# Sparse path: the three bf16 pieces of the per-node source score held in one tensor, expanded by one matmul per edge chunk, and summed on the Vector engine

A Trainium2 kernel in raw Bass, reviewed for correctness before it was run.

## The reference

~~~python
import numpy as np
import jax
import jax.numpy as jnp
def _softmax(x, axis=-1):
    return jax.nn.softmax(x, axis=axis)
def _gelu(x):
    return jax.nn.gelu(x, approximate=True)
def _silu(x):
    return jax.nn.silu(x)
def _sigmoid(x):
    return jax.nn.sigmoid(x)
def _layernorm(x, axis=-1, eps=1e-5):
    m = jnp.mean(x, axis=axis, keepdims=True)
    v = jnp.var(x, axis=axis, keepdims=True)
    return (x - m) / jnp.sqrt(v + eps)
def _scatter_add(tgt, idx, src, axis=0):
    return tgt.at[idx].add(src)
def _segment_sum(src, seg, n):
    return jax.ops.segment_sum(src, seg, n)
kernel_name = 'mk_adj_preln_d4_adj_256_5be0ea'
def setup_inputs(seed: int = 0):
    np.random.seed(seed)
    _w = jnp.asarray
    def _rec_inputs():
        import jax
        import jax.numpy as jnp
        _gk = jax.random.key(seed)
        x = -0.000929 + 1 * jax.random.normal(jax.random.fold_in(_gk, 1), (4096, 256), jnp.float32)
        _a = jax.random.bernoulli(jax.random.fold_in(_gk, 2), 0.000976562, (4096, 4096))
        _a = jnp.logical_or(_a, jnp.swapaxes(_a, -1, -2))
        _a = jnp.logical_or(_a, jnp.eye(4096, dtype=bool))
        adj = _a.astype(jnp.int32)
        return x, adj
    x, adj = _rec_inputs()
    def _L0_gnn_setup():
        import jax, jax.numpy as jnp
        import numpy as np
        N, IN_DIM, OUT_DIM, HEADS = (4096, 256, 256, 4)
        HEAD_DIM = OUT_DIM // HEADS
        key = jax.random.key(seed)
        k1, k2, k3, k4 = jax.random.split(key, 4)
        h = jax.random.normal(k1, (N, IN_DIM), dtype=jnp.float32)
        adj = jax.random.randint(k2, (N, N), 0, 2).astype(jnp.int32)
        idx = jnp.arange(N)
        adj = adj.at[idx, idx].set(1)
        W = jax.random.normal(k3, (IN_DIM, OUT_DIM), dtype=jnp.float32) / np.sqrt(IN_DIM).astype(np.float32)
        a = jax.random.normal(k4, (HEADS, 2 * HEAD_DIM), dtype=jnp.float32) * 0.1
        return {'h': h, 'adj': adj, 'W': W, 'a': a}
    _L0_gnn_all = _L0_gnn_setup()
    _L0_gnn_in = {k: v for k, v in _L0_gnn_all.items() if k in ('W', 'a', )}
    del _L0_gnn_all
    def _L1_gnn_setup():
        import jax, jax.numpy as jnp
        import numpy as np
        NEG_INF = -9000000000000000.0
        key = jax.random.key(seed)
        k1, k2, k3, k4 = jax.random.split(key, 4)
        N, F = (8192, 256)
        node = jax.random.normal(k1, (N, F), dtype=jnp.float32)
        adj = jax.random.randint(k2, (N, N), 0, 2, dtype=jnp.int32)
        W = jax.random.normal(k3, (F, F), dtype=jnp.float32) * (1.0 / np.sqrt(F))
        a = jax.random.normal(k4, (2 * F, 1), dtype=jnp.float32) * (1.0 / np.sqrt(F))
        return {'node': node, 'adj': adj, 'W': W, 'a': a}
    _L1_gnn_all = _L1_gnn_setup()
    _L1_gnn_in = {k: v for k, v in _L1_gnn_all.items() if k in ('W', 'a', )}
    del _L1_gnn_all
    def _L2_gnn_setup():
        import jax, jax.numpy as jnp
        import numpy as np
        IN_FEATURES = 256
        OUT_FEATURES = 256
        HEADS = 4
        F_HEAD = OUT_FEATURES // HEADS
        N = 4096
        key = jax.random.key(seed)
        k_adj, k_in, k_w, k_phi = jax.random.split(key, 4)
        adj = jax.random.randint(k_adj, (N, N), 0, 2, dtype=jnp.int32)
        x = jax.random.normal(k_in, (N, IN_FEATURES), dtype=jnp.float32)
        lim_w = float(np.sqrt(6.0 / (IN_FEATURES + F_HEAD)))
        weights = jax.random.uniform(k_w, (HEADS, IN_FEATURES, F_HEAD), jnp.float32, -lim_w, lim_w)
        biases = jnp.zeros((HEADS, F_HEAD), jnp.float32)
        lim_p = float(np.sqrt(6.0 / (2 * F_HEAD + 1)))
        phis = jax.random.uniform(k_phi, (HEADS, 2 * F_HEAD, 1), jnp.float32, -lim_p, lim_p)
        return {'adj': adj, 'input': x, 'weights': weights, 'biases': biases, 'phis': phis}
    _L2_gnn_all = _L2_gnn_setup()
    _L2_gnn_in = {k: v for k, v in _L2_gnn_all.items() if k in ('weights', 'biases', 'phis', )}
    del _L2_gnn_all
    def _L3_gnn_setup():
        import jax, jax.numpy as jnp
        import numpy as np
        NHEAD = 4
        HEAD_DIM = 64
        def _split_heads(t):
            N = t.shape[0]
            return t.reshape(N, NHEAD, HEAD_DIM).transpose(1, 0, 2)
        key = jax.random.key(seed)
        ks = jax.random.split(key, 8)
        N, D = (8192, 256)
        s = 1.0 / np.sqrt(D)
        return {'x': jax.random.normal(ks[0], (N, D), dtype=jnp.float32), 'edge': jax.random.randint(ks[1], (N, N), 0, 2, dtype=jnp.int32), 'Wq': jax.random.normal(ks[2], (D, D), dtype=jnp.float32) * s, 'bq': jax.random.normal(ks[3], (D,), dtype=jnp.float32) * 0.01, 'Wk': jax.random.normal(ks[4], (D, D), dtype=jnp.float32) * s, 'bk': jax.random.normal(ks[5], (D,), dtype=jnp.float32) * 0.01, 'Wv': jax.random.normal(ks[6], (D, D), dtype=jnp.float32) * s, 'bv': jax.random.normal(ks[7], (D,), dtype=jnp.float32) * 0.01}
    _L3_gnn_all = _L3_gnn_setup()
    _L3_gnn_in = {k: v for k, v in _L3_gnn_all.items() if k in ('Wq', 'bq', 'Wk', 'bk', 'Wv', 'bv', )}
    del _L3_gnn_all
    return {
        "x": x,
        "adj": adj,
        "L0_gnn_W": _L0_gnn_in["W"],
        "L0_gnn_a": _L0_gnn_in["a"],
        "L1_gnn_W": _L1_gnn_in["W"],
        "L1_gnn_a": _L1_gnn_in["a"],
        "L2_gnn_weights": _L2_gnn_in["weights"],
        "L2_gnn_biases": _L2_gnn_in["biases"],
        "L2_gnn_phis": _L2_gnn_in["phis"],
        "L3_gnn_Wq": _L3_gnn_in["Wq"],
        "L3_gnn_bq": _L3_gnn_in["bq"],
        "L3_gnn_Wk": _L3_gnn_in["Wk"],
        "L3_gnn_bk": _L3_gnn_in["bk"],
        "L3_gnn_Wv": _L3_gnn_in["Wv"],
        "L3_gnn_bv": _L3_gnn_in["bv"],
    }
def reference(x, adj, L0_gnn_W, L0_gnn_a, L1_gnn_W, L1_gnn_a, L2_gnn_weights, L2_gnn_biases, L2_gnn_phis, L3_gnn_Wq, L3_gnn_bq, L3_gnn_Wk, L3_gnn_bk, L3_gnn_Wv, L3_gnn_bv):
    import jax
    import jax.numpy as jnp
    def _L0_gnn_ref(h, adj, W, a):
        import jax, jax.numpy as jnp
        import numpy as np
        N, IN_DIM, OUT_DIM, HEADS = (4096, 256, 256, 4)
        HEAD_DIM = OUT_DIM // HEADS
        n = h.shape[0]
        heads, two_d = a.shape
        d = two_d // 2
        Wh = (h @ W).reshape(n, heads, d)
        s_i = jnp.einsum('nhd,hd->nh', Wh, a[:, :d])
        s_j = jnp.einsum('nhd,hd->nh', Wh, a[:, d:])
        e = s_i[:, None, :] + s_j[None, :, :]
        e = jax.nn.leaky_relu(e, negative_slope=0.2)
        e = jnp.where((adj == 0)[:, :, None], -jnp.inf, e)
        alpha = jax.nn.softmax(e, axis=1)
        out = jnp.einsum('ijh,jhd->ihd', alpha, Wh).reshape(n, heads * d)
        return jax.nn.elu(out)
    def _L1_gnn_ref(node, adj, W, a):
        import jax, jax.numpy as jnp
        import numpy as np
        NEG_INF = -9000000000000000.0
        h = node @ W
        Fdim = W.shape[0]
        s1 = h @ a[:Fdim, 0]
        s2 = h @ a[Fdim:, 0]
        e = jax.nn.leaky_relu(s1[:, None] + s2[None, :], negative_slope=0.01)
        e = jnp.where(adj > 0, e, jnp.float32(NEG_INF))
        att = jax.nn.softmax(e, axis=1)
        return h + att @ node
    def _L2_gnn_ref(adj, input, weights, biases, phis):
        import jax, jax.numpy as jnp
        import numpy as np
        IN_FEATURES = 256
        OUT_FEATURES = 256
        HEADS = 4
        F_HEAD = OUT_FEATURES // HEADS
        N = 4096
        x_prime = jnp.einsum('nd,hdf->hnf', input, weights) + biases[:, None, :]
        phi_src = phis[:, :F_HEAD, 0]
        phi_dst = phis[:, F_HEAD:, 0]
        s_src = jnp.einsum('hnf,hf->hn', x_prime, phi_src)
        s_dst = jnp.einsum('hnf,hf->hn', x_prime, phi_dst)
        S = s_src[:, :, None] + s_dst[:, None, :]
        S = jax.nn.leaky_relu(S, negative_slope=0.2)
        mask = adj.astype(jnp.float32) + jnp.eye(N, dtype=jnp.float32) > 0
        S_masked = jnp.where(mask[None, :, :], S, jnp.float32(-1000000000.0))
        attention = jax.nn.softmax(S_masked, axis=-1)
        h = jnp.einsum('hij,hjf->hif', attention, x_prime)
        h_concat = jnp.transpose(h, (1, 0, 2)).reshape(N, HEADS * F_HEAD)
        return h_concat
    def _L3_gnn_ref(x, edge, Wq, bq, Wk, bk, Wv, bv):
        import jax, jax.numpy as jnp
        import numpy as np
        NHEAD = 4
        HEAD_DIM = 64
        def _split_heads(t):
            N = t.shape[0]
            return t.reshape(N, NHEAD, HEAD_DIM).transpose(1, 0, 2)
        q = _split_heads(x @ Wq + bq)
        k = _split_heads(x @ Wk + bk)
        v = _split_heads(x @ Wv + bv)
        mask = (edge.T.astype(jnp.float32) - 1.0) * 10000.0
        scores = jnp.einsum('hnd,hmd->hnm', q, k) / np.sqrt(HEAD_DIM)
        scores = scores + mask[None, :, :]
        attn = jax.nn.softmax(scores, axis=-1)
        ctx = jnp.einsum('hnm,hmd->hnd', attn, v)
        return ctx.transpose(1, 0, 2).reshape(x.shape[0], NHEAD * HEAD_DIM)
    h = jnp.maximum(_layernorm(x, axis=-1), 0.0)
    x = x + _L0_gnn_ref(h, adj, L0_gnn_W, L0_gnn_a)
    h = jnp.maximum(_layernorm(x, axis=-1), 0.0)
    x = x + _L1_gnn_ref(h, adj, L1_gnn_W, L1_gnn_a)
    h = jnp.maximum(_layernorm(x, axis=-1), 0.0)
    x = x + _L2_gnn_ref(adj, h, L2_gnn_weights, L2_gnn_biases, L2_gnn_phis)
    h = jnp.maximum(_layernorm(x, axis=-1), 0.0)
    x = x + _L3_gnn_ref(h, adj, L3_gnn_Wq, L3_gnn_bq, L3_gnn_Wk, L3_gnn_bk, L3_gnn_Wv, L3_gnn_bv)
    return x
_drawn_inputs = setup_inputs
def setup_inputs(seed=0):
    import zlib
    import numpy as np
    out = dict(_drawn_inputs(seed))
    spreads = {'L2_gnn_biases': (0.0, 0.1)}
    factors = {'L3_gnn_bq': 64.0, 'L3_gnn_bk': 64.0, 'L3_gnn_bv': 8.0}
    for name, (base, spread) in spreads.items():
        noise = np.random.default_rng([zlib.crc32(name.encode()), seed]).standard_normal(out[name].shape)
        drawn = base * np.exp(spread * noise) if base else spread * noise
        out[name] = jnp.asarray(drawn.astype(out[name].dtype))
    for name, factor in factors.items():
        out[name] = (out[name] * factor).astype(out[name].dtype)
    return out
~~~

## The kernel before

This version passed the check below.

Parts that the change does not touch are left out, as marked.

~~~python
import concourse.bass as bass
from concourse import mybir
from contextlib import ExitStack
F32 = mybir.dt.float32
BF16 = mybir.dt.bfloat16
FP8 = mybir.dt.float8e4
I32 = mybir.dt.int32
I16 = mybir.dt.int16
ALU = mybir.AluOpType
ACT = mybir.ActivationFunctionType
AX = mybir.AxisListType.X
P = 128
N = 4096
D = 256
T = N // P
SLOTS = 24
KT = 10
EC = KT * P
FW = 1296
EPS = 1e-5
SEG = -1e38
HC = 6
HE = HC * P
HW = HE + 8
QB = (0, 6)
RATE = (1, 1, 2, 1)
EARLY = 60
GW = D + 8
REACH = 4900.0
ENGINES = ("sync", "gpsimd", "scalar", "vector", "tensor")
# ... lines 31 to 38 left out
LAYERS = [Layer(0, 4, 0.2, 1e30), Layer(1, 1, 0.01, 9e15), Layer(2, 4, 0.2, 1e9), Layer(3, 4, None, None)]
# ... lines 40 to 74 left out
class Dense:
    def __init__(self, nc, ctx, io, sems):
        self.nc, self.io, self.sems = nc, io, sems
        self.phases = []
        sb = lambda n, s, d=F32: ctx.enter_context(nc.sbuf_tensor("d_" + n, s, d))
        dr = lambda n, s: nc.dram_tensor("d_" + n, s, F32).ap()
# ... lines 81 to 130 left out
    def load(self, out, src):
        self.step("scalar", lambda e, i=None: e.dma_start(out, src(i) if callable(src) else src,
                                                       allow_slow_non_contiguous=True), dma=True)
    def store(self, dst, src):
        self.step("scalar", lambda e, i=None: e.dma_start(dst(i) if callable(dst) else dst, src,
                                                       allow_slow_non_contiguous=True), dma=True)
    def rows(self, dram):
        return lambda i: dram[bass.ds(i * P, P), :]
    def weights(self, L):
# ... lines 140 to 144 left out
        for s in (1, 0):
# ... lines 146 to 149 left out
            self.step("vector", lambda e, i=None, dst=dst: e.tensor_reduce(
                wx[:, :, dst:dst + H], self.c16[:, 0:2 * D].rearrange("p (k h d) -> p k h d", k=2, h=H), AX, ALU.add))
            if L.n == 2:
                self.step("vector", lambda e, i=None, s=s: e.tensor_tensor(
                    self.c16[0:1, 0:D], bx[0:1, 0:D], ab[0:1, s, :], ALU.mult))
                self.step("vector", lambda e, i=None, dst=dst: e.tensor_reduce(
                    bx[0:1, dst:dst + H], self.c16[0:1, 0:D].rearrange("p (h d) -> p h d", h=H), AX, ALU.add))
    def prologue(self, L, ps):
        st, x, h, pr = self.st, self.x, self.h, self.pr
        H = L.heads
# ... lines 160 to 173 left out
        for a, b, k in parts:
            def project(e, i, a=a, b=b, k=k):
# ... lines 176 to 178 left out
                if L.n >= 2:
                    m = e.matmul(ps[k][:, 0:b - a], self.one[0:1, :], self.bx[0:1, a:b], start=False, stop=True)
                return m
            self.step("tensor", project)
# ... lines 183 to 198 left out
    def attend(self, L, ps):
# ... lines 200 to 207 left out
        V = lambda fn: self.step("vector", fn)
# ... lines 209 to 226 left out
        for h in range(H):
            if L.n == 3:
                r = 64 * (h % 2)
                for g in range(8):
                    self.step("tensor", lambda e, i, g=g, r=r, h=h: e.matmul(
                        ps[1][:], self.qT[r:r + 64, h // 2, :], self.kt[r:r + 64, h // 2, 512 * g:512 * g + 512],
                        start=True, stop=True))
                    V(lambda e, i, g=g: e.scalar_tensor_tensor(
                        c16[:, 512 * g:512 * g + 512], ps[1][:], 0.125, mk[:, 512 * g:512 * g + 512], ALU.mult, ALU.add))
            else:
# ... lines 237 to 239 left out
                V(lambda e, i: e.tensor_tensor(c16[:], c16[:], mk[:], ALU.add))
            V(lambda e, i: e.reduce_max(st[:, 0:1], c16[:], AX))
            V(lambda e, i: e.tensor_scalar(st[:, 1:2], st[:, 0:1], -1.0, None, ALU.mult))
            self.step("scalar", lambda e, i: e.activation(c16[:], c16[:], ACT.Exp, bias=st[:, 1:2], accum_out=st[:, 2:3]))
# ... lines 244 to 266 left out
    def build(self, ps):
# ... lines 268 to 273 left out
        self.step("gpsimd", lambda e, i=None: e.iota(self.c16[:, 0:T], [[P, T]], base=0, channel_multiplier=1,
                                                     allow_small_or_imprecise_dtypes=True))
        self.store(self.rd, self.c16[:, 0:T])
        self.step("gpsimd", lambda e, i=None: e.iota(self.cols[:], [[1, N]], base=0, channel_multiplier=0,
                                                     allow_small_or_imprecise_dtypes=True))
        self.end(1)
        for L in LAYERS:
# ... lines 281 to 285 left out
def load_weights(L, io, wx, ab, bx, load):
    if L.n == 3:
        for j, w in enumerate("qkv"):
            load(wx[:, :, D * j:D * j + D], io["W" + w].rearrange("(k p) n -> p k n", p=P))
            load(bx[0:1, D * j:D * j + D], io["b" + w].unsqueeze(0))
        return
    if L.n == 2:
        for k in range(2):
            load(wx[:, k, 0:D].rearrange("p (h f) -> p h f", h=4),
                 io["weights"][:, P * k:P * k + P, :].rearrange("h p f -> p h f"))
        load(bx[0:1, 0:D], io["biases"].rearrange("h f -> (h f)").unsqueeze(0))
    else:
        load(wx[:, :, 0:D], io[f"W{L.n}"].rearrange("(k p) n -> p k n", p=P))
    for s in range(2):
        if L.n == 0:
            v = io["a0"][:, 64 * s:64 * s + 64]
        elif L.n == 1:
            v = io["a1"][D * s:D * s + D, :].rearrange("n o -> o n")
        else:
            v = io["phis"][:, 64 * s:64 * s + 64, :].rearrange("h d o -> h (d o)")
        load(ab[:, s, :].rearrange("p (h d) -> p h d", h=L.heads), v.partition_broadcast(P))
class Sparse:
    def __init__(self, nc, ctx, io, ps):
        self.nc, self.io, self.ps = nc, io, ps
        self.Q = Queues()
        sem = lambda n: Sem(ctx.enter_context(nc.semaphore("s_" + n)))
        self.sv, self.ss, self.sp, self.sg = sem("v"), sem("s"), sem("p"), sem("g")
        self.s_adj = [sem(f"adj{n}") for n in range(3)]
        self.s_x = [sem(f"x{n}") for n in range(8)]
        self.s_w = sem("w")
        self.s_lst, self.s_sym = sem("lst"), sem("sym")
        self.s_flag = sem("flag")
        self.s_seg = sem("seg")
        self.s_d0 = [sem("d00"), sem("d01")]
        self.s_tab = [sem("tab0"), sem("tab1")]
        self.s_qst = [sem("qs0"), sem("qs1")]
        self.s_qld = [sem("ql0"), sem("ql1")]
        self.s_gat = [sem(f"gat{n}") for n in range(8)]
        self.s_out = sem("out")
        dr = lambda n, s, d=F32: nc.dram_tensor("s_" + n, s, d).ap()
        self.flag_d, self.sym_d = dr("flag", [1, 1], I32), dr("sym", [1, 1], I32)
        self.seg_d = dr("segments", [T, FW], BF16)
        self.tab_d = [dr(f"tab{L.n}", [N, L.row]) for L in LAYERS]
        self.q_d = dr("q", [N, 3 * D], BF16)
        def sb(n, s, d=F32, c=ctx):
            return c.enter_context(nc.sbuf_tensor("s_" + n, s, d))
        self.ident, self.iota1 = sb("ident", [P, P]), sb("iota1", [P, P])
        self.ones, self.identb = sb("ones", [P, P]), sb("identb", [P, P], BF16)
        self.xs = sb("xs", [P, T, D])
        self.ST = sb("ST", [P, T, EC], FP8)
        ji = sb("ji", [P, T * SLOTS])
        self.lst = ji[:].rearrange("p (t s) -> p t s", t=T)
        self.irel, self.idx = (ji[:, T * KT * n:T * KT * (n + 1)].rearrange("p (t k) -> p t k", t=T) for n in range(2))
        self.idx = self.idx.bitcast(I32)
        self.wx, self.bx = sb("wx", [P, 2, 3 * D + 8]), sb("bx", [1, 3 * D + 8])
        self.bs, self.onesb = sb("bs", [3, 3 * D], BF16), sb("onesb", [3, P], BF16)
        self.tb = sb("tb", [P, 4 * 264])
        self.hb = sb("hb", [P, 2, D])
        self.hT = sb("hT", [P, 2, 2, P])
        self.stat = sb("stat", [P, 64])
        self.si = [sb(f"si{n}", [P, T, 4], BF16) for n in range(3)]
        self.sr = sb("sr", [P, 16])
        self.tmp = sb("tmp", [P, 3, 512])
        self.qs = sb("qs", [P, 2, 3 * D], BF16)
        with ExitStack() as own:
            s2 = lambda n, s, d=F32: sb(n, s, d, own)
            self.adj, self.ks = s2("adj", [P, 3, N], I32), s2("ks", [P, 2, N], I32)
            self.key, self.junk = s2("key", [P, N], I32), s2("junk", [P, N], mybir.dt.uint8)
            self.deg = s2("deg", [P, T])
            early = self.qs[:].rearrange("p b n -> p (b n)").bitcast(F32)
            self.cand = early[:, 0:256].rearrange("p (c n) -> p c n", c=2)
            self.cand2 = early[:, 256:384]
            self.lst16 = early[:, 0:T * SLOTS // 2]
            self.met = self.qs[:].rearrange("p b n -> p (b n)")[:, 0:40 * SLOTS]
            self.small = early[:, 480:736].rearrange("p (s t) -> p s t", s=8)
        with ExitStack() as own:
            s2 = lambda n, s, d=F32: sb(n, s, d, own)
            s2("early", [P, EARLY * LAYERS[0].row])
            self.rh = [s2("rh0", [P, T, 26], BF16), s2("rh1", [P, T, 26], BF16)]
            self.kk, self.jv = s2("kk", [P, 40]), s2("jv", [P, 40])
            self.eix, self.i24 = s2("eix", [P, KT]), s2("i24", [P, SLOTS])
            u = s2("u", [P, 2 * EC + T * 26 + 40 * 24 + 16])
            self.iotaE = u[:, 0:EC]
            self.sgn = u[:, EC:2 * EC].bitcast(BF16).rearrange("p (b n) -> p b n", b=2)
            self.rl = u[:, 2 * EC:2 * EC + T * 26].rearrange("p (t s) -> p t s", t=T)
            self.eq = u[:, 2 * EC + T * 26:2 * EC + T * 26 + 960].rearrange("p (c s) -> p c s", c=40)
            self.irt, self.seg, self.segb = u[0:T, 0:EC], u[0:T, EC:EC + FW], u[0:T, EC + FW:EC + FW + FW // 2].bitcast(BF16)
        with ExitStack() as own:
            s2 = lambda n, s, d=F32: sb(n, s, d, own)
            self.gb = s2("gb", [P, 80 * 272])
            self.S = s2("S", [P, 2, 4, P])
            self.F = s2("F", [32, HE])
            self.d0 = s2("d0", [32, 2, HW], BF16)
            self.pw = s2("pw", [P, 2, 40])
            self.sc, self.sc2 = s2("sc", [P, 160]), s2("sc2", [P, 192])
            self.y = s2("y", [P, D])
            self.em = s2("em", [P, D])
            self.rc = s2("rc", [P, 2, 4])
            self.own, self.hit = s2("own", [P, 2, 40]), s2("hit", [P, 40])
            self.missed = s2("missed", [P, 16])
            self.qr = s2("qr", [P, D])
    def V(self, fn, *w):
        return self.Q.put("vector", fn, *w, (self.sv, self.sv.n - 1), sem=self.sv)
    def S_(self, fn, *w):
        return self.Q.put("scalar", fn, *w, (self.ss, self.ss.n - 1), sem=self.ss)
    def PE(self, fn, *w):
        return self.Q.put("tensor", fn, *w, sem=self.sp)
    def G(self, fn, *w):
        return self.Q.put("gpsimd", fn, *w, sem=self.sg)
    def dma(self, sem, out, src, *w, eng="sync"):
        return self.Q.put(eng, lambda e: e.dma_start(out, src, allow_slow_non_contiguous=True), *w, sem=sem, by=16)
    def bank(self, b, a=0, n=512):
        return self.ps[:, 512 * b + a:512 * b + a + n]
    def constants(self):
        ident, ones, iota1 = self.ident, self.ones, self.iota1
        a = self.G(lambda e: e.memset(ident[:], 0.0))
        self.t_ident = self.G(lambda e: e.affine_select(
            out=ident[:], in_=ident[:], compare_op=ALU.not_equal, fill=1.0, base=0, pattern=[[-1, P]],
            channel_multiplier=1), a)
        self.t_ones = self.G(lambda e: e.memset(ones[:], 1.0))
        self.t_iota1 = self.G(lambda e: e.iota(iota1[:], [[1, P]], base=1, channel_multiplier=0,
                                               allow_small_or_imprecise_dtypes=True))
        self.t_key = self.G(lambda e: e.iota(self.key[:], [[1, N]], base=1, channel_multiplier=0))
        self.S_(lambda e: e.activation(self.onesb[:], ones[0:3, :], ACT.Copy), self.t_ones)
# ... lines 410 to 414 left out
    def weights(self, L, *free):
# ... lines 416 to 418 left out
        H = L.heads
# ... lines 420 to 422 left out
        if L.n != 3:
            for s in (1, 0):
                dst = D + (H if s == 0 else 0)
                a = self.V(lambda e, s=s: e.tensor_tensor(prod, wx[:, :, 0:D], wide(ab[:, s, :], 1, 2), ALU.mult), t)
                t = self.V(lambda e, dst=dst: e.tensor_reduce(
                    wx[:, :, dst:dst + H], prod.rearrange("p k (h d) -> p k h d", h=H), AX, ALU.add), a)
                if L.n == 2:
                    a = self.V(lambda e, s=s: e.tensor_tensor(prod[0:1, 0, :], bx[0:1, 0:D], ab[0:1, s, :], ALU.mult), t)
                    t = self.V(lambda e, dst=dst: e.tensor_reduce(
                        bx[0:1, dst:dst + H], prod[0:1, 0, :].rearrange("p (h d) -> p h d", h=H), AX, ALU.add), a)
        if L.n == 3:
            b = bx[0:1, 0:3 * D]
# ... lines 435 to 443 left out
    def find(self, filler):
        adj, ks, key = self.adj, self.ks, self.key
        F = 3328
# ... lines 447 to 478 left out
    def bound(self, loads):
# ... lines 480 to 486 left out
        V, S_ = self.V, self.S_
# ... lines 488 to 494 left out
        g = self.stat[0:1, 56:60]
        v = V(lambda e: e.tensor_reduce(g, b[:, 0:D].rearrange("p (h d) -> p h d", h=4), AX, ALU.add), v)
        v = V(lambda e: e.reduce_max(self.stat[0:1, 60:61], g, AX), v)
        self.t_bound = V(lambda e: e.tensor_scalar(self.stat[0:1, 61:62], self.stat[0:1, 60:61], 8.0 * REACH, None,
                                                   ALU.is_le), v)
# ... lines 500 to 510 left out
    def decide(self):
# ... lines 512 to 518 left out
        tri = self.G(lambda e: e.affine_select(out=up, in_=self.ones[:], compare_op=ALU.is_gt, fill=0.0, base=0,
                                               pattern=[[1, P]], channel_multiplier=-1), self.t_ones, self.t_w)
        rowk = self.G(lambda e: e.iota(rk, [[P, T]], base=1, channel_multiplier=1, allow_small_or_imprecise_dtypes=True))
        V = self.V
        a = V(lambda e: e.tensor_scalar(flat, lst[:], 0.0, None, ALU.is_gt), self.t_lst, self.t_deg)
        a = V(lambda e: e.tensor_reduce(sm[:, 1, :], flat, AX, ALU.add), a)
        b = V(lambda e: e.tensor_tensor(flat, lst[:], wide(rk, 2, SLOTS), ALU.is_equal), a, rowk)
        b = V(lambda e: e.tensor_reduce(sm[:, 2, :], flat, AX, ALU.add), b)
        off = self.PE(lambda e: last_of(
            e.matmul(self.bank(0, 0, T), up, deg[:], start=True, stop=True),
            e.matmul(self.bank(0, T, T), self.ones[:], deg[:], start=True, stop=True)), tri, self.t_deg)
        c = V(lambda e: e.tensor_tensor(sm[:, 3, :], sm[:, 1, :], deg[:], ALU.is_equal), a)
        d = V(lambda e: e.tensor_scalar(sm[:, 4, :], self.bank(0, T, T), float(EC), None, ALU.is_le), off)
        self.t_off = V(lambda e: e.tensor_copy(sm[:, 5, :], self.bank(0, 0, T)), off)
        d = V(lambda e: e.tensor_tensor(sm[:, 3, :], sm[:, 3, :], sm[:, 4, :], ALU.add), c, d)
        d = V(lambda e: e.tensor_tensor(sm[:, 3, :], sm[:, 3, :], sm[:, 2, :], ALU.add), d, b)
        d = V(lambda e: e.reduce_sum(self.stat[:, 63:64], sm[:, 3, :], AX), d)
        d = V(lambda e: e.tensor_tensor(self.stat[0:1, 63:64], self.stat[0:1, 63:64], self.stat[0:1, 61:62], ALU.add),
              d, self.t_bound)
        p = self.PE(lambda e: e.matmul(self.bank(0, 64, 1)[0:1, :], self.stat[:, 63:64], self.ones[:, 0:1], start=True,
                                       stop=True), d, self.t_off)
        self.flag = self.adj[0:1, 1, 0:1]
        f = V(lambda e: e.tensor_scalar(self.flag, self.bank(0, 64, 1)[0:1, :], float(3 * N + 1), None, ALU.is_equal), p)
        self.t_flag = self.dma(self.s_flag, self.flag_d, self.flag, f)
    def edges(self, filler=None):
        sm, lst, rl, rh, ST = self.small, self.lst, self.rl, self.rh, self.ST
        V, ps = self.V, self.ps
        t_e = self.G(lambda e: e.iota(self.iotaE, [[1, EC]], base=0, channel_multiplier=0,
                                      allow_small_or_imprecise_dtypes=True), self.t_flag)
        t_c = self.G(lambda e: last_of(
            e.iota(self.eix[:], [[P, KT]], base=0, channel_multiplier=1, allow_small_or_imprecise_dtypes=True),
            e.iota(self.i24[:], [[1, SLOTS]], base=0, channel_multiplier=0, allow_small_or_imprecise_dtypes=True),
            e.iota(rl[:, :, 25:26], [[0, T]], base=1, channel_multiplier=1, allow_small_or_imprecise_dtypes=True)))
        self.t_own = self.G(lambda e: e.iota(self.own[:, 0, :].rearrange("p (t k) -> p t k", t=4), [[P, 4], [0, KT]], base=0,
                                             channel_multiplier=0, allow_small_or_imprecise_dtypes=True), self.t_flag)
        t_end = V(lambda e: e.tensor_tensor(sm[:, 6, :], sm[:, 5, :], self.deg[:], ALU.add), self.t_off)
        t_beg = V(lambda e: e.tensor_scalar(sm[:, 7, :], sm[:, 5, :], -1.0, 0.5, ALU.mult, ALU.add), t_end)
# ... lines 556 to 560 left out
        for t in range(T):
            g = self.S_(lambda e, t=t: e.activation(self.sgn[:, t % 2, :], self.iotaE, ACT.Sign,
                                                    bias=sm[:, 7, t:t + 1]), t_e, t_beg, st[t - 2] if t > 1 else None)
            st.append(V(lambda e, t=t: e.scalar_tensor_tensor(ST[:, t, :], self.iotaE, sm[:, 6, t:t + 1],
                                                              self.sgn[:, t % 2, :], ALU.is_lt, ALU.is_equal,
                                                              saturate=False), g))
        used = [None, None]
        self.t_idx = []
        for g in range(8):
            h = g % 2
            for j in range(4):
                t = 4 * g + j
                def rows(e, t=t, j=j, h=h):
                    for k in range(KT):
                        for s in range(2):
                            m = e.matmul(self.bank(4 * h + j, 26 * k, 26), ST[:, t, P * k:P * k + P], rh[s][:, t, :],
                                         start=(s == 0), stop=(s == 1))
                    return m
                pe = self.PE(rows, st[t], t_rh, used[h])
            B = ps[:, 2048 * h:2048 * h + 2048].rearrange("p (j n) -> p j n", j=4)[:, :, 0:260].rearrange(
                "p j (k s) -> p j k s", k=KT)
            kk4 = self.kk[:].rearrange("p (j k) -> p j k", j=4)
            eq4 = self.eq[:].rearrange("p (j k) s -> p j k s", j=4)
            a = V(lambda e, B=B, kk4=kk4: e.tensor_tensor(kk4, wide(self.eix[:], 1, 4), B[:, :, :, 24], ALU.subtract), pe)
            b = V(lambda e, B=B, g=g: e.tensor_copy(self.irel[:, 4 * g:4 * g + 4, :], B[:, :, :, 25]))
            a = V(lambda e: e.tensor_tensor(self.eq[:], wide(self.i24[:], 1, 40), wide(self.kk[:], 2, SLOTS),
                                            ALU.is_equal), a)
            a = V(lambda e, B=B, eq4=eq4: e.tensor_tensor(eq4, eq4, B[:, :, :, 0:24], ALU.mult), a)
            used[h] = a
            a = V(lambda e: e.tensor_reduce(self.jv[:], self.eq[:], AX, ALU.add), a)
            t_idx = V(lambda e, g=g: e.tensor_scalar(self.idx[:, 4 * g:4 * g + 4, :].rearrange("p t k -> p (t k)"),
                                                     self.jv[:], -1.0, 0.0, ALU.add, ALU.max), a)
            self.t_idx.append(t_idx)
        def back(e):
            for k in range(KT):
                m = e.transpose(ps[0:T, P * k:P * k + P], self.irel[:, :, k], self.ident[:])
            return m
# ... lines 598 to 607 left out
    def tables(self, L, q0, m, w=()):
        V, S_, PE, ps, st = self.V, self.S_, self.PE, self.ps, self.stat
        xs, tb, hb, hT, wx = self.xs, self.tb, self.hb, self.hT, self.wx
        H = L.heads
# ... lines 612 to 646 left out
        def projected(j, hd, cp):
            t = q0 + j
            b = t % 2
            def proj(out, a, c, bias):
                def run(e):
                    for k in range(2):
                        x = e.matmul(out, hT[:, b, k, :], wx[:, k, a:c], start=(k == 0), stop=(k == 1 and not bias))
                    if L.n == 3:
                        x = e.matmul(out, self.onesb[:], self.bs[:, a:c], start=False, stop=True)
                    elif bias:
                        x = e.matmul(out, self.ones[0:1, :], self.bx[0:1, a:c], start=False, stop=True)
                    return x
                return run
            if L.n == 3:
                kv, qp = self.bank(7), self.bank(0, 0, D)
                pk = PE(proj(kv, D, 3 * D, True), cp, self.t_w, f.get(("bank", 7)), self.t_ones)
                pq = PE(proj(qp, 0, D, True), f.get(("bank", 0)))
                f[f"hT{b}"] = f["wx"] = pq
                yield
# ... lines 666 to 713 left out
        src = tbq[:, 0:m, D + H:D + 2 * H]
        si, r = self.si, self.sr[:, 0:m * H].rearrange("p (j h) -> p j h", j=m)
        a = V(lambda e: e.tensor_copy(si[0][:, sl, 0:H], src), s1, *[f.get("si")])
        yield
        a = V(lambda e: e.tensor_tensor(r, src, si[0][:, sl, 0:H], ALU.subtract), a)
        yield
        a = V(lambda e: e.tensor_copy(si[1][:, sl, 0:H], r), a)
        yield
        a = V(lambda e: e.tensor_tensor(si[2][:, sl, 0:H], r, si[1][:, sl, 0:H], ALU.subtract), a)
        f["tb"] = d
        f["tbv"] = a
# ... lines 725 to 727 left out
    def rows(self, L, t, n=1):
        at, size = t % L.ring, KT * L.row
        return self.gb[:, at * size:(at + n) * size]
    def gather(self, L, t):
        gb, W, slot = self.rows(L, t), L.row, t % L.ring
        for k in range(KT):
            c = slot * KT + k
            waits = self.t_tab + [self.t_lst16] if t < L.ring else []
            if k == 0:
# ... lines 737 to 739 left out
            self.t_got[t] = self.Q.put("gpsimd", lambda e, k=k: e.indirect_dma_start(
                gb[:, W * k:W * k + W], None, self.tab_d[L.n],
                bass.IndirectOffsetOnAxis(ap=self.idx[:, t, k:k + 1], axis=0)),
                self.t_idx[t // 4], *waits, sem=self.s_gat[slot], by=16)
    def segments(self, L, n, t0, G):
        b, H = n % 2, L.heads
        for half in range(2):
            d = self.dma(self.s_d0[b], self.d0[half * G * H:(half + 1) * G * H, b, :],
                         wide(self.seg_d[t0:t0 + G, 512 * half:512 * half + HW], 1, H), self.t_seg,
                         self.free.get(f"d0{b}"))
        return [self.t_got[t] for t in range(t0, t0 + G)], d
    def scores(self, L, n, t0, G, tok):
        V, S_, PE, ps = self.V, self.S_, self.PE, self.ps
        b, H = n % 2, L.heads
        GH = G * H
        f = self.free
        got, d0t = tok
        W = L.row
        g4 = self.rows(L, t0, G).rearrange("p (t k w) -> p t k w", t=G, k=KT)
        sc = self.sc[:, 0:KT * GH].rearrange("p (k t h) -> p k t h", k=KT, t=G)
        raw = self.sc[:, 0:KT * GH].rearrange("p (k n) -> p k n", k=KT)
        twice = self.sc2[:, 0:2 * HC * GH].rearrange("p (k s n) -> p k s n", k=HC, s=2)
        pcol = slice(D - 4, D) if L.n == 3 else slice(D, D + H)
        pv = g4[:, :, :, pcol].rearrange("p t k h -> p k t h")
        if L.n == 3:
            for t in range(G):
                def expand(c, t=t):
                    def run(e):
                        for i in range(2):
                            k = 2 * c + i
                            for s in range(3):
                                m = e.matmul(self.bank(QB[c % 2], D * i, D), self.ST[:, t0 + t, P * k:P * k + P],
                                             self.qs[:, (t0 + t) % 2, D * s:D * s + D], start=(s == 0), stop=(s == 2))
                        return m
                    return PE(run, self.t_ql[t0 + t], f.get(("bank", QB[c % 2])))
                def part(c):
                    return self.tmp[:, c % 3, :].rearrange("p (k d) -> p k d", k=2)
                def total(c, v, t=t):
                    return V(lambda e: e.tensor_reduce(
                        sc[:, 2 * c:2 * c + 2, t, :], part(c).rearrange("p k (h d) -> p k h d", h=4), AX, ALU.add), v,
                        f.get("sc"))
                ex = [expand(0), expand(1)]
                v = []
                for c in range(5):
                    v.append(V(lambda e, t=t, c=c: e.tensor_tensor(
                        part(c), self.bank(QB[c % 2]).rearrange("p (k d) -> p k d", k=2), g4[:, t, 2 * c:2 * c + 2, 0:D],
                        ALU.mult), ex[c], got[t]))
                    f["bank", QB[c % 2]] = v[c]
                    if c + 2 < 5:
                        ex.append(expand(c + 2))
                    if c:
                        total(c - 1, v[c - 1])
                    yield
                a, pe = total(4, v[4]), ex[-1]
                self.query(t0 + t + 2, pe)
            for s in range(2):
                c = S_(lambda e, s=s: e.activation(twice[:, :, s, :], raw[:, 4 * s:4 * s + HC, :], ACT.Copy), a,
                       f.get("twice"))
            f["sc"] = a = c
        else:
            sx = self.bank(3, 0, KT * GH)
            def expand(e):
                for t in range(G):
                    for k in range(KT):
                        o = k * GH + t * H
                        for s in range(3):
                            m = e.matmul(sx[:, o:o + H], self.ST[:, t0 + t, P * k:P * k + P],
                                         self.si[s][:, t0 + t, 0:H], start=(s == 0), stop=(s == 2))
                return m
            pe = PE(expand, self.t_si_all, f.get(("bank", 2)))
            f["si"] = pe
            a = V(lambda e: e.tensor_tensor(sc, sx.rearrange("p (k t h) -> p k t h", k=KT, t=G), pv, ALU.add), pe, *got,
                  f.get("sc"))
            f["bank", 2] = a
            yield
            for s in range(2):
                a = V(lambda e, s=s: e.scalar_tensor_tensor(twice[:, :, s, :], raw[:, 4 * s:4 * s + HC, :], L.slope,
                                                            raw[:, 4 * s:4 * s + HC, :], ALU.mult, ALU.max), a,
                      f.get("twice"))
            f["sc"] = a
        pc = ps[0:2 * GH, 1024:1024 + HE]
        def turn(e):
            for k in range(HC):
                x = e.transpose(pc[:, P * k:P * k + P], twice[:, k, :, :].rearrange("p s n -> p (s n)"), self.ident[:])
            return x
        pe = PE(turn, a, f.get(("bank", 2)))
        f["twice"] = pe
        yield
        F, d0 = self.F[0:2 * GH, :], self.d0[0:2 * GH, b, :]
        a = V(lambda e: e.tensor_tensor_scan(F, d0[:, 0:HE], pc, SEG, ALU.add, ALU.max), pe, d0t, f.get("F"))
        yield
        a = V(lambda e: e.tensor_tensor_scan(F[:, ::-1], d0[:, HE:0:-1], F[:, ::-1], SEG, ALU.add, ALU.max), a)
        f[f"d0{b}"] = a
        yield
        a = V(lambda e: e.tensor_tensor(F, pc, F, ALU.subtract), a)
        yield
        pt = self.bank(2, 0, HC * 2 * GH)
        def turn_back(e):
            for k in range(HC):
                x = e.transpose(pt[:, 2 * k * GH:2 * (k + 1) * GH], F[:, P * k:P * k + P], self.ident[0:2 * GH, 0:2 * GH])
            return x
        pe = PE(turn_back, a)
        f["F"] = pe
        yield
        pd = pv
        if L.n == 1:
            self.t_sum[n] = V(lambda e: e.memset(pv, 1.0))
            pd = self.pw[:, b, 0:KT * G].rearrange("p (k t h) -> p k t h", k=KT, t=G)
        pt5 = pt.rearrange("p (k s t h) -> p k s t h", k=HC, s=2, t=G)
        for s in range(2):
            for t in range(G):
                self.t_p[n] = f["bank", 2] = S_(lambda e, s=s, t=t: e.activation(
                    pd[:, 5 * s:5 * s + 5, t, :], pt5[:, s:s + 5, s, t, :], ACT.Exp), pe, f.get(f"pw{b}"))
        yield
    def mutual(self, n, t0, G, got):
        V = self.V
        m = KT * G
        g16 = self.rows(LAYERS[0], t0, G).bitcast(I16).rearrange("p (c w) -> p c w", c=m)
        theirs = g16[:, :, 2 * (D + 4):2 * (D + 4) + SLOTS]
        met = self.met[:, 0:m * SLOTS].rearrange("p (c s) -> p c s", c=m)
        irel = self.irel[:, t0:t0 + G, :].rearrange("p t k -> p (t k)")
        own, hit = self.own[:, 1, 0:m], self.hit[:, 0:m]
        a = V(lambda e: e.scalar_tensor_tensor(own, irel, float(P * t0), self.own[:, 0, 0:m], ALU.add, ALU.add),
              self.t_own)
        a = V(lambda e: e.tensor_tensor(met, theirs, wide(own, 2, SLOTS), ALU.is_equal), a, *got, self.t_lst16)
        yield
        self.t_met = V(lambda e: e.tensor_reduce(hit, met, AX, ALU.add), a)
        a = V(lambda e: e.scalar_tensor_tensor(hit, hit, -1.0, irel, ALU.add, ALU.mult), self.t_met)
        yield
        self.t_missed = V(lambda e: e.reduce_sum(self.missed[:, n:n + 1], hit, AX), a)
        yield
    def symmetric(self, groups):
        missed, o = self.missed, self.bank(2, 0, 1)[0:1, :]
        a = self.V(lambda e: e.reduce_sum(missed[:, 15:16], missed[:, 0:groups], AX), self.t_missed)
        p = self.PE(lambda e: e.matmul(o, missed[:, 15:16], self.ones[:, 0:1], start=True, stop=True), a,
                    self.free["bank", 2])
        sym = missed[0:1, 14:15].bitcast(I32)
# ... lines 877 to 882 left out
    def combine(self, L, n, t0, G):
# ... lines 884 to 886 left out
        W = L.row
        g4 = self.rows(L, t0, G).rearrange("p (t k w) -> p t k w", t=G, k=KT)
        lo, v0 = (D - 4, D) if L.n == 3 else (0, 0)
        p0 = D - 4 if L.n == 3 else D
        width = 260 if L.n == 3 else D + H
        def out(t):
            ob = 4 + (t0 + t) % 2
            o = self.bank(ob, 0, width)
            return (ob, o, o[:, 4:260], o[:, 0:4]) if L.n == 3 else (ob, o, o[:, 0:D], o[:, D:D + H])
        banks = {0: (0, 1), 1: (0, 1), 2: (1,), 3: (1, 7)}[L.n]
        def weigh(t):
# ... lines 898 to 901 left out
            for u in range(3):
                k0, k1 = 4 * u, min(4 * u + 4, KT)
                if u in L.by_scalar:
                    for k in range(k0, k1):
# ... lines 906 to 914 left out
        def stage(t, u, z, bk):
            many = min(4, KT - 4 * u)
            def turn(e):
                for i in range(many):
                    k = 4 * u + i
                    x = e.matmul(self.bank(bk, P * i, P), self.ST[:, t0 + t, P * k:P * k + P], self.identb[:],
                                 start=True, stop=True)
                return x
            pe = PE(turn, f.get(("bank", bk)))
            if L.n == 1:
                for i in range(many):
                    o = (4 * u + i) * G + t
                    s = S_(lambda e, i=i, o=o: e.activation(self.S[:, z, i, :], self.bank(bk, P * i, P), ACT.Copy,
                                                            scale=self.pw[:, b, o:o + 1]), pe, self.t_p[n], f.get(f"S{z}"))
                f[f"pw{b}"] = s
            else:
                s = S_(lambda e: e.activation(self.S[:, z, 0:many, :].rearrange("p i n -> p (i n)"), self.bank(bk, 0, P * many),
                                              ACT.Copy), pe, f.get(f"S{z}"))
            f["bank", bk] = s
            return s
        def add(t, u, z, s, m):
            ob, o, _, _ = out(t)
            def agg(e):
                for i in range(min(4, KT - 4 * u)):
                    k = 4 * u + i
                    x = e.matmul(o, self.S[:, z, i, :], g4[:, t, k, lo:lo + width], start=(k == 0), stop=(k == KT - 1))
                return x
            f[f"S{z}"] = pe = PE(agg, m, s, f.get(("bank", ob)) if u == 0 else None)
            if u == 2:
                f["gb", (t0 + t) % L.ring] = self.t_agg[t] = pe
        def finish(t):
            tt = t0 + t
            ob, o, ov, op = out(t)
            x = xs[:, tt, :]
# ... lines 949 to 986 left out
    def layer(self, L):
        sizes = [2] * 16 if L.n == 3 else [2, 2] + [4] * 7
        groups, t0 = [], 0
        for s in sizes:
            groups.append((t0, s))
            t0 += s
        nxt = LAYERS[L.n + 1] if L.n < 3 else None
        self.t_si_all = self.t_si
# ... lines 995 to 1010 left out
        side = iter(())
        for n, (t0, G) in enumerate(groups):
            for _ in ahead if n else begin(0):
                next(side, None)
# ... lines 1015 to 1018 left out
            start, most = (0, 5) if L.n == 3 else (4 * G - 5, 99)
            for i, _ in enumerate(self.combine(L, n, t0, G)):
                for _ in range(RATE[L.n]):
                    next(side, None)
# ... lines 1023 to 1025 left out
            for _ in side:
                pass
            for t in range(t0 + L.ring, min(t0 + G + L.ring, T)):
                self.gather(L, t)
            if nxt:
                side = self.tables(nxt, t0, G, (self.t_x_new,))
        if L.n == 0:
            self.symmetric(len(groups))
# ... lines 1034 to 1057 left out
def program(nc, x, adj, W0, a0, W1, a1, weights, biases, phis, Wq, bq, Wk, bk, Wv, bv, out):
    io = dict(x=x, adj=adj, W0=W0, a0=a0, W1=W1, a1=a1, weights=weights, biases=biases, phis=phis,
              Wq=Wq, bq=bq, Wk=Wk, bk=bk, Wv=Wv, bv=bv, out=out)
    with ExitStack() as ctx:
        ps = ctx.enter_context(nc.psum_tensor("ps", [P, 4096], F32))
        banks = [ps[:, 512 * n:512 * n + 512] for n in range(8)]
        sems = {n: Sem(ctx.enter_context(nc.semaphore("g_" + n))) for n in ENGINES + ("dma",)}
# ... lines 1065 to 1107 left out
_INS = ["x", "adj", "L0_gnn_W", "L0_gnn_a", "L1_gnn_W", "L1_gnn_a", "L2_gnn_weights", "L2_gnn_biases", "L2_gnn_phis",
        "L3_gnn_Wq", "L3_gnn_bq", "L3_gnn_Wk", "L3_gnn_bk", "L3_gnn_Wv", "L3_gnn_bv"]
def kernel(**inputs):
# ... lines 1111 to 1116 left out
    for name in _INS:
        a = _np.ascontiguousarray(inputs[name])
        arrays[f"in_{name}_dram"] = a
        args.append(nc.dram_tensor(f"in_{name}_dram", a.shape, _mybir.dt.from_np(a.dtype), kind="ExternalInput").ap())
    args.append(nc.dram_tensor("out_0_dram", (4096, 256), _mybir.dt.float32, kind="ExternalOutput").ap())
# ... lines 1122 to 1125 left out
~~~

## The change

In layers 0 to 2 each node's score is split into three bf16 pieces, which one-hot matmuls spread to the edges. Previously three matmuls per chunk accumulated the pieces in PSUM. The new version stores the pieces side by side in `si3`, so one matmul of 3·H columns per chunk writes all three. A Vector `tensor_reduce` then sums them into `sc`, and a separate `tensor_tensor` adds the gathered neighbour score. This cuts the small matmuls in `expand` to a third for one extra Vector instruction per group.

~~~diff
--- before.py
+++ after.py
@@ -342,9 +342,10 @@
         self.tb = sb("tb", [P, 4 * 264])
         self.hb = sb("hb", [P, 2, D])
         self.hT = sb("hT", [P, 2, 2, P])
         self.stat = sb("stat", [P, 64])
-        self.si = [sb(f"si{n}", [P, T, 4], BF16) for n in range(3)]
+        self.si3 = sb("si", [P, T, 3, 4], BF16)
+        self.si = [self.si3[:, :, n, :] for n in range(3)]
         self.sr = sb("sr", [P, 16])
         self.tmp = sb("tmp", [P, 3, 512])
         self.qs = sb("qs", [P, 2, 3 * D], BF16)
         with ExitStack() as own:
@@ -796,22 +797,22 @@
                 c = S_(lambda e, s=s: e.activation(twice[:, :, s, :], raw[:, 4 * s:4 * s + HC, :], ACT.Copy), a,
                        f.get("twice"))
             f["sc"] = a = c
         else:
-            sx = self.bank(3, 0, KT * GH)
+            sx = self.bank(3, 0, 3 * KT * GH)
             def expand(e):
                 for t in range(G):
                     for k in range(KT):
-                        o = k * GH + t * H
-                        for s in range(3):
-                            m = e.matmul(sx[:, o:o + H], self.ST[:, t0 + t, P * k:P * k + P],
-                                         self.si[s][:, t0 + t, 0:H], start=(s == 0), stop=(s == 2))
+                        o = 3 * (k * GH + t * H)
+                        m = e.matmul(sx[:, o:o + 3 * H].rearrange("p (s h) -> p s h", s=3),
+                                     self.ST[:, t0 + t, P * k:P * k + P], self.si3[:, t0 + t, :, 0:H], start=True, stop=True)
                 return m
             pe = PE(expand, self.t_si_all, f.get(("bank", 2)))
             f["si"] = pe
-            a = V(lambda e: e.tensor_tensor(sc, sx.rearrange("p (k t h) -> p k t h", k=KT, t=G), pv, ALU.add), pe, *got,
-                  f.get("sc"))
+            a = V(lambda e: e.tensor_reduce(sc.rearrange("p k t h -> p (k t) h"), sx.rearrange(
+                "p (c s h) -> p c h s", c=KT * G, s=3), AX, ALU.add), pe, f.get("sc"))
             f["bank", 2] = a
+            a = V(lambda e: e.tensor_tensor(sc, sc, pv, ALU.add), a, *got)
             yield
             for s in range(2):
                 a = V(lambda e, s=s: e.scalar_tensor_tensor(twice[:, :, s, :], raw[:, 4 * s:4 * s + HC, :], L.slope,
                                                             raw[:, 4 * s:4 * s + HC, :], ALU.mult, ALU.max), a,
~~~

## The check

The check is the build for the chip, then a run in the instruction-level simulator with its race detector on. The run must end, and the outputs must be finite and agree with the reference within bounds. The ways it can end:

A. it passes
B. a data race: two accesses to the same memory (SBUF, PSUM or DRAM) that nothing orders, a PSUM bank conflict among them
C. a semaphore race: a wait that different increments can meet, or an increment or clear that is not ordered with a wait and can change what the wait sees
D. deadlock or hang: instructions wait on each other for ever, whether the build finds the cycle, the simulator stops, or the run times out
E. NaN or inf turns up in an output or on the way
F. wrong values: finite, but they differ from the reference by more than the check allows
G. a read of memory that was never written or still holds another tile's data, or an access out of bounds
H. the build refuses the kernel: no space, an operand or instruction that the hardware rules do not allow, or a check of the builder such as low-precision accumulation
I. the chip stops the program with an error

## The review, before the run

**PSUM extent.** `sx = self.bank(3, 0, 3 * KT * GH)` is largest for G=4, H=4, at 3·10·16 = 480 fp32 columns, within the 512 of a bank. G=2, H=4 takes 240 and layer 1 takes 120. The last output starts at 3·(9·16 + 3·4) = 468 and ends at 480.

**PSUM reuse.** `pc` covers columns 1024 to 1791, all of bank 2 and the first half of bank 3, so it overlapped the old `sx` as well.
- `expand` waits on `("bank", 2)`, which is the last Exp of the previous group. That Exp follows `turn_back`, which follows the Vector reads of `pc`.
- `turn` waits on the second `twice` write, which follows the reduce that is the only reader of `sx`. Setting `f["bank", 2] = a` at the reduce is therefore right, because the add no longer touches PSUM.
- The wider range adds columns 256 to 479 of bank 3. The visible code places other work in banks 0, 1, 2, 4, 5, 6 and 7 during the layers. The left-out lines of `tables` are not visible, but any other engine pairing in bank 3 would already have been a bank conflict.
- `edges` also uses bank 3, in columns 0 to 259. The first group's old write overlapped that range too, and its ordering is unchanged.

**Accumulation flags.** Every matmul is now `start=True, stop=True`, and nothing accumulates over several instructions. By the Trainium skill's PSUM page, `first_mm` clears written-bits over the bank but leaves data, so earlier columns survive.

**Index map.** The output offset is `o = 3 * (k * GH + t * H)` = 3H·(kG + t), which gives layout (c, s, h) with c = (k t). The reader splits `"p (c s h) -> p c h s"` and reduces the innermost s. Its output, `sc` as `(k t) h`, has k stride G·H and t stride H, so the merge is legal. With H=1 the moving operand is [P, 3, 1] with step 4, and the output has the same shape.

**Tensor reduce form.** Three free dimensions in and two out is the form layer 3 already uses in `total`. Input and output are fp32, with only one PSUM operand.

**Vector ordering.** `V` waits automatically only for `self.sv.n - 1`, so adjacent operations need an explicit token.
- The add takes `a` from the reduce.
- The first `scalar_tensor_tensor` takes the add's token, and the second takes the first's.
- The reduce waits `pe` and `f.get("sc")`, which covers the previous group's readers of `sc`.

**Gather waits.** `*got` moved from the PSUM read to the add, which is the first reader of `pv` here. Slot reuse still waits for `t_agg`, downstream of the add through `twice`, the transposes and Exp. The yield count is unchanged.

**The shared `si3`.** `self.si[n]` is now an access pattern, and `si[0][:, sl, 0:H]` still indexes it correctly. Next-layer writes cover tiles `sl`, while `expand` reads whole tiles of 12 elements, so different tiles stay disjoint even as byte intervals. The first write waits `f.get("si")`, and the later piece writes chain through `a`. `t_si_all` should cover the last piece, as the old third matmul needed. Columns 0:H of all three pieces are written, so no unwritten bytes are read.

**Space.** 32·3·4·2 = 768 bytes replaces 3·256 bytes.

**Numerics.** One-hot selection of each piece, followed by an fp32 sum of three, reproduces the same split-and-sum. The later add of `pv` rounds as before.

**Least trusted.** The matmul with a two-dimensional free pattern on both output and moving operand deserves the least trust. The shapes match ([P, 3, H] on both sides), and the SBUF page of the Trainium skill describes operands as 4-D patterns, so refusal looks unlikely. The hidden bank choices in `tables` come second.

Chances: A 90%, B 3%, C 1%, D 1%, E 0.5%, F 2%, G 0.5%, H 1.5%, I 0.5%.

Forecast: A

## The result

The version passed the check.

## Which parts matter

Each of these was run through the same check:

- the change without its part at lines 800 to 800 (from `sx = self.bank(3, 0, KT * GH)`) of the kernel before: was refused by the build ("ValueError: Cannot solve for h in group ["c", "s", "h"]. input_dims = [["p"], ["c", "s", "h"]], input_shape = [128, 80], assignments = {"c": 20, "s": 3} /   line 1084, in choose: sparse() /   line 1090, in go_on: middle.emit(name, e)")
- the change without its part at lines 804 to 807 (from `o = k * GH + t * H`) of the kernel before: read memory that it had not written, or went out of bounds ("RuntimeError: Attempt to read data for psum tensor ps (id: 1) accessed memory that's partially uninitialized")

## Why

The two ends of the new layout have to agree, and they do. The writer places piece s, head h of chunk k and tile t at `o = 3 * (k * GH + t * H)` plus s·H + h. The reader unpacks `"p (c s h) -> p c h s"` with c = k·G + t, the same address, since 3H·(kG + t) equals `o`. The sum over s lands in `sc` at (k t) h, where `pv` is then added.

The runs with a part left out show that the wider extent and the new matmul block are both needed.
- With the old extent `sx = self.bank(3, 0, KT * GH)`, the build refused the reader's pattern. The message gives 80 columns with c = 20 and s = 3, which is a group of G = 2, H = 4. Since 80 is not a multiple of 60, no h exists; the right extent is 240.
- With the old matmul block, the run stopped with `accessed memory that's partially uninitialized` on `ps`. That block puts each H-wide result at `k * GH + t * H` and fills only the first third of the extent: 80 of 240 columns, or 160 of 480. The reduce then reads past what this step wrote. The message does not say which group it was. `edges` writes columns 0 to 259 of bank 3 earlier, so the 480-column read of a G = 4 group is the likelier place; this is an inference.

The widest use is G = 4, H = 4: 3·10·16 = 480 columns, and a bank holds 512. A fifth tile per group would need 600 and leave the bank (not run).

Every matmul now carries `start=True, stop=True` and writes its own columns once. Starting one chunk does not spoil the earlier ones, because a start clears written-bits and not data. The old code relied on the same property, since each offset began with its own start.

Order in PSUM: `expand` waits for `f.get(("bank", 2))`, which for a group after the first of its layer is the last Exp of the previous group. That Exp comes after `turn_back`, and so after the Vector reads of `pc`, which overlaps half of bank 3. The reduce waits for `pe`. The transposes in `turn` write over part of `sx`, but they wait for the second `twice` write, which follows the add and the reduce. Releasing the bank at the reduce (`f["bank", 2] = a`) is sound because the add reads only `sc` and `pv`.

Order on the Vector engine: `V` by itself waits for all but the latest Vector instruction, so the neighbouring add needs the reduce's token. It has it in `V(lambda e: e.tensor_tensor(sc, sc, pv, ALU.add), a, *got)`. Without `a` the add could read `sc` before the reduce finished (not run). `*got` sits on the same line, which is the first read of the gathered rows in this branch. Left on the reduce instead, it would still have come before the add, only earlier than needed (not run).

`si3` keeps the old views through `self.si = [self.si3[:, :, n, :] for n in range(3)]`, so the writers in `tables` are unchanged. Layer 1 reads `0:H` with H = 1 out of rows of four, all of it written.

The runs do not isolate the `si3` part, the split reduce and add, or the moved `*got`. The tokens there rest on reading the code and on the whole version passing.

## On a chip

The Trainium skill's PSUM page says that two engines in one bank and 32-partition quadrant at once raise an error status and can give wrong data, that a lost accumulation bit gives wrong numbers with no error, and that a start clears bits and leaves data; the pass agrees with the code on this but is not a silicon run. Nothing shown times the version, so whether fewer matmuls outweigh the strided PSUM reduce is open.

## The review in hindsight

The forecast was right. The step that decided it was the index map: "The output offset is `o = 3 * (k * GH + t * H)` = 3H·(kG + t)", matched against the reader's `"p (c s h) -> p c h s"`. The two runs with a part left out failed exactly where that map and the extent were broken. The token check, "The add takes `a` from the reduce", closed the most likely race in the new pair of Vector instructions.

The matmul with a two-dimensional free pattern was named as least trusted; it built and ran.

One argument was weaker than it looked. On the wider range in bank 3, the review says "any other engine pairing in bank 3 would already have been a bank conflict". That covers simultaneous access by two engines. It does not cover a value parked in columns 160 to 479 and read later in proper turn: the old `expand` wrote at most columns 0 to 159, and the new one would overwrite it. The review counts the added columns from 256, but `pc` reaches columns 160 to 255 on at most 32 partitions, so on the other partitions the added range starts at 160. Only the visible bank choices spoke against this, and the pass of the whole version supports it.

## What to carry to other kernels

When partial results stop being accumulated in place and are laid side by side, check three things with numbers: the writer's offset formula, the reader's unpacking pattern, and the extent of the buffer. In the runs here a stale extent failed at build, because the old column count did not divide by the new pattern, and a stale writer left the reader on unwritten columns. Neither message is certain elsewhere: a count that happens to divide would pass the reader's pattern, and columns that earlier work had written through the same tensor would be read as finite wrong values (not run). Work out the widest group against the 512 fp32 columns of a bank.
